# A change to a kernel

A Trainium2 kernel in raw Bass. Each change is traced through the code before it is run; then its result is given, and at the end why.

## The inputs

From the reference program:

~~~python
kernel_name = 'mk_conv_seq_d4_conv_nchw256_r2_39f99b'
~~~

The reference program's inputs, by name, type and shape:

~~~text
x: float32 [32, 128, 32, 32]
L0_conv_weight: float32 [4, 4, 32]
L0_conv_bias: float32 [4, 32]
L1_conv_ln_w: float32 [128]
L1_conv_ln_b: float32 [128]
L1_conv_W_in: float32 [512, 128]
L1_conv_conv_w: float32 [256, 4]
L1_conv_conv_b: float32 [256]
L1_conv_W_x: float32 [40, 256]
L1_conv_W_dt: float32 [256, 8]
L1_conv_b_dt: float32 [256]
L1_conv_A_log: float32 [256, 16]
L1_conv_Dp: float32 [256]
L1_conv_W_out: float32 [128, 256]
L2_conv_Wq: float32 [128, 128]
L2_conv_bq: float32 [128]
L2_conv_Wk: float32 [128, 128]
L2_conv_bk: float32 [128]
L2_conv_Wv: float32 [128, 128]
L2_conv_bv: float32 [128]
L2_conv_gamma: float32 [1]
L3_conv_theta_w: float32 [64, 128]
L3_conv_phi_w: float32 [64, 128]
L3_conv_conv_w: float32 [128, 128]
L3_conv_gamma: float32 [128]
L3_conv_beta: float32 [128]
~~~

## The kernel

This version passes the check below. Parts that the changes do not touch are left out, as marked.

~~~python
from contextlib import ExitStack
import concourse.bass as bass
from concourse import mybir
NB, C, HH, WW = 32, 128, 32, 32
L = HH * WW
F = C // 4
DI = 2 * C
NH = DI // C
NS = 16
KC = 4
DR = C // 16
CH = 512
NCH = L // CH
BCR = 2 * NS
NROW = 3 * BCR
TB = L // 128
HD = C // 2
STEPS = NCH * NS
TILES = TB
GT = 2
NG = 2 * TILES // GT
GL = GT * 128
EPS0, EPS_LN, EPS_BN = 1e-5, 1e-5, 1e-5
def build(nc, x, w0, b0, ln_w, ln_b, w_in, conv_w, conv_b, w_x, w_dt, b_dt, a_log, dp, w_out,
          w_q, b_q, w_k, b_k, w_v, b_v, gam, th_w, ph_w, cv_w, bn_g, bn_b, out):
    fp32, bf16 = mybir.dt.float32, mybir.dt.bfloat16
    ALU = mybir.AluOpType
    ACT = mybir.ActivationFunctionType
    AX = mybir.AxisListType.X
    ctx = ExitStack()
    with ctx:
        def sb(name, shape, dt=fp32):
            return ctx.enter_context(nc.sbuf_tensor(name, shape, dt))
        def pb(name, shape):
            return ctx.enter_context(nc.psum_tensor(name, shape, fp32))
        def sem(name):
            return ctx.enter_context(nc.semaphore(name))
        x2_dram = nc.dram_tensor("x2_scratch", [NB, C, L], fp32).ap()
        f_dram = nc.dram_tensor("f_scratch", [NB, C, L], fp32).ap()
        ident = sb("ident", [128, 128])
        mask32 = sb("mask32", [128, 32])
        sel = sb("sel", [128, BCR, 128], bf16)
        cent = sb("cent", [128, 128])
        avg = sb("avg", [128, 128])
        m0 = sb("m0", [128, 128])
# ... lines 46 to 88 left out
        bc = sb("bc", [128, L], bf16)
        mid = sb("mid", [128, CH], bf16)
        da = sb("da", [128, 2, NH, CH])
        dbu = sb("dbu", [128, 2, NH, CH])
        hs = sb("hs", [128, 2, NH, CH])
        hlast = sb("hlast", [128, NS, NH])
        cs = sb("cs", [128, 2, CH])
        pa = sb("pa", [128, 2, NH, CH])
        pc = sb("pc", [128, NH, CH])
        x1 = sb("x1", [128, L])
        x1g = sb("x1g", [128, L])
        qa = sb("qa", [128, L])
        ka = sb("ka", [128, L])
# ... lines 102 to 114 left out
        SLOTS = len(fbuf)
        ROUNDS = NB // (2 * SLOTS)
        psE = pb("psE", [128, 2, CH])
        psY = pb("psY", [128, NH, CH])
        psR = pb("psR", [128, CH])
        psT = pb("psT", [128, 2, CH])
        psA = pb("psA", [128, CH])
        def flat(t):
            return t[:, :, :].rearrange("p a n -> p (a n)")
        def split(t):
            return flat(t).rearrange("p (j n) -> p j n", j=TB)
        S = {}
        def s(name):
            if name not in S:
                S[name] = sem(name)
            return S[name]
        for name in ("weights_in", "consts_made", "setup_chain", "mean0", "stats_chain", "stats_act",
                     "st_centred", "st_turned", "st_copied", "st_gram",
                     "x_in", "xr_in0", "xr_in1", "x2_out", "f_out", "fin_chain", "fin_act", "pe_setup",
                     "fscaled", "fsum"):
            s(name)
        for k in range(4):
            s(f"xl{k}")
        for k in range(SLOTS):
            s(f"fl{k}")
            s(f"out{k}")
        PER = dict(
            cent_mm=NCH, xcen_ok=NCH, sq_ok=NCH, var_mm=NCH, lnv_ok=NCH, rs_ok=NCH, xn_ok=NCH,
            xi_mm=2 * NCH, xi_ok=2 * NCH, tap0=2 * NCH, conv=2 * (KC - 1) * NCH, z_mm=2 * NCH, z_ok=2 * NCH, xc_ok=2 * NCH,
            dbl_mm=NCH, dt_ok=NCH, hi_ok=NCH, r1_ok=NCH, midb_ok=NCH, mid_ok=NCH, r2_ok=NCH, low_ok=NCH,
            dpre_mm=2 * NCH, sp_abs=2 * NCH, sp_relu=2 * NCH, sp_exp=2 * NCH, sp_ln=2 * NCH,
            delta_ok=2 * NCH, du_ok=2 * NCH,
            b_mm=STEPS, c_mm=STEPS, dbu_ok=STEPS, c_ok=STEPS, da_ok=2 * STEPS, h_ok=2 * STEPS,
            hlast_ok=NS, prod=STEPS, pair=STEPS // 2, pair_mm=STEPS // 2, g_ok=NCH,
            x1_mm=NCH, x1_ok=NCH, x1g_ok=NCH,
            q_mm=1, k_mm=2, v_mm=2, q_ok=1, k_ok=2, v_ok=2,
            e_mm=16, nm_ok=16, p_ok=16, turn=32, pt_ok=32, rinv_ok=16, pn_ok=16, av_mm=NG,
            out_ok=NG, bn_ok=NG // 2,
        )
        for name in PER:
            s(name)
        def wait(eng, name, b, k):
            value = b * PER[name] + k
            if isinstance(value, int) and value <= 0:
                return
            eng.wait_ge(S[name], value)
        def at(eng, name, value):
            if isinstance(value, int) and value <= 0:
                return
            eng.wait_ge(S[name], value)
        PARAMS = [
# ... lines 166 to 176 left out
        TILE_AT = [6, 7, 11, 12, 13, 14, 15, 16]
        TILE_STEP = {16 * m + TILE_AT[t]: (m, t) for m in range(2) for t in range(TILES)}
        LATE = 4
        AT_C, AT_X, AT_Z, AT_P = 2, 5, 9, 11
        AT_R, AT_Q, AT_V = 3, 4, 6
        def cols(c):
            return slice(c * CH, (c + 1) * CH)
        mark = {}
        with nc.Block() as block:
            @block.gpsimd
            def _(pool):
                n = [0]
                def link(ins):
                    n[0] += 1
                    ins.then_inc(S["consts_made"], 1)
                    pool.wait_ge(S["consts_made"], n[0])
                link(pool.memset(ident[:, :], 0.0))
                link(pool.affine_select(out=ident[:, :], in_=ident[:, :], compare_op=ALU.not_equal, fill=1.0,
# ... lines 195 to 204 left out
                def front(fb, fc, r):
                    h = {AT_P + 3: 0, AT_P + 4: 1}.get(r)
                    if h is not None:
                        i = 2 * fc + h + 1
                        wait(pool, "sp_relu", fb, i)
                        wait(pool, "sp_ln", fb, i)
                        pool.tensor_tensor(delta[:, h, cols(fc)], delta[:, h, cols(fc)], sp_l[:, h, :], ALU.add
                                           ).then_inc(S["delta_ok"], 1)
                        wait(pool, "delta_ok", fb, i)
                        wait(pool, "xc_ok", fb, i)
                        wait(pool, "x1_mm", fb - 1, fc + 1)
                        pool.tensor_tensor(du[:, h, cols(fc)], delta[:, h, cols(fc)], xc[:, h, cols(fc)], ALU.mult
                                           ).then_inc(S["du_ok"], 1)
                def products(b, k):
                    pair, sl = k // 2, k % 2
                    wait(pool, "h_ok", b, 2 * k + 2)
                    wait(pool, "c_ok", b, k + 1)
                    c_all = cs[:, sl, :].unsqueeze(1).to_broadcast([128, NH, CH])
                    if k % 2 == 0:
                        wait(pool, "pair_mm", b, pair - 1)
                        pool.tensor_tensor(pa[:, pair % 2, :, :], hs[:, sl, :, :], c_all, ALU.mult
                                           ).then_inc(S["prod"], 1)
                    else:
                        wait(pool, "pair", b, pair)
                        pool.tensor_tensor(pc[:, :, :], hs[:, sl, :, :], c_all, ALU.mult
                                           ).then_inc(S["prod"], 1)
                    if k < NS:
                        pool.tensor_copy(hlast[:, k, :], hs[:, sl, :, CH - 1]).then_inc(S["hlast_ok"], 1)
                    if k % 2 == 1:
                        wait(pool, "prod", b, k + 1)
                        pool.tensor_tensor(pa[:, pair % 2, :, :], pa[:, pair % 2, :, :], pc[:, :, :], ALU.add
                                           ).then_inc(S["pair"], 1)
                def image(b, scan, more):
                    for c in range(NCH):
                        for r in range(NS):
                            if c == 0 and scan:
                                front(b, 1, r)
                            if c == 1 and more:
                                front(b + 1, 0, r)
                            if scan:
                                products(b, NS * c + r)
# ... lines 246 to 253 left out
            def _(dve):
# ... lines 255 to 259 left out
                def link(ins, name="stats_chain"):
                    n[0] += 1
                    ins.then_inc(S[name], 1)
                    dve.wait_ge(S[name], n[0])
# ... lines 264 to 272 left out
                def stat(m):
                    for q in range(2):
                        at(dve, "st_turned", 2 * m + q + 1)
                        at(dve, "st_gram", 2 * m + q - 1)
                        dve.tensor_copy(turned[q], psT[:, q, :]).then_inc(S["st_copied"], 1)
# ... lines 278 to 292 left out
                def cov(i, j):
                    return q0[:, 5 * i + j:5 * i + j + 1]
                def mean(i):
                    return q0[:, 5 * i + 4:5 * i + 5]
                def low(i, j):
                    return q0[:, 20 + 4 * i + j:21 + 4 * i + j]
                def inv(i, j):
                    return q0[:, 36 + 4 * i + j:37 + 4 * i + j]
                def mix(k, i):
                    return q0[:, 52 + 4 * k + i:53 + 4 * k + i]
# ... lines 303 to 350 left out
                def front(fb, fc, r):
# ... lines 352 to 358 left out
                    if r == AT_Z + 2:
                        wait(dve, "r1_ok", fb, fc + 1)
                        dve.tensor_copy(mid[2 * BCR:NROW, :], rem[2 * BCR:NROW, 0, :]).then_inc(S["mid_ok"], 1)
                    if r == AT_Z + 3:
                        wait(dve, "mid_ok", fb, fc + 1)
                        dve.tensor_tensor(rem[2 * BCR:NROW, 1, :], rem[2 * BCR:NROW, 0, :], mid[2 * BCR:NROW, :],
                                          ALU.subtract).then_inc(S["r2_ok"], 1)
                    if r == AT_Z + 4:
                        wait(dve, "r2_ok", fb, fc + 1)
                        dve.tensor_copy(bc[2 * BCR:NROW, cols(fc)], rem[2 * BCR:NROW, 1, :]).then_inc(S["low_ok"], 1)
                def normed(fb, fc):
                    wait(dve, "rs_ok", fb, fc + 1)
                    wait(dve, "xcen_ok", fb, fc + 1)
                    dve.tensor_tensor(xn[:, :], xcen[:, :], rstd[:, :], ALU.mult).then_inc(S["xn_ok"], 1)
                def rows(fb, fc):
                    wait(dve, "dbl_mm", fb, fc + 1)
                    dve.tensor_copy(dts[NROW:NROW + DR, :], psE[NROW:NROW + DR, 0, :]).then_inc(S["dt_ok"], 1)
                    wait(dve, "hi_ok", fb, fc + 1)
                    dve.tensor_tensor(rem[0:NROW, 0, :], psE[0:NROW, 0, :], bc[0:NROW, cols(fc)], ALU.subtract
                                      ).then_inc(S["r1_ok"], 1)
                def inputs(b, k):
                    ch, sl = k // NS, k % 2
                    wait(dve, "b_mm", b, k + 1)
                    if k % NS == 0:
                        wait(dve, "du_ok", b, NH * (ch + 1))
                    wait(dve, "h_ok", b, 2 * (k - 1))
                    dve.tensor_tensor(dbu[:, sl, :, :], psR[:, :].unsqueeze(1).to_broadcast([128, NH, CH]),
                                      du[:, :, cols(ch)], ALU.mult).then_inc(S["dbu_ok"], 1)
                def scans(b, k):
                    ch, n_ = divmod(k, NS)
                    sl = k % 2
                    wait(dve, "prod", b, k - 1)
                    wait(dve, "hlast_ok", b, min(k - 1, NS))
                    if ch:
                        wait(dve, "hlast_ok", b, n_ + 1)
                    wait(dve, "dbu_ok", b, k + 1)
                    for h in range(NH):
                        wait(dve, "da_ok", b, 2 * k + h + 1)
                        dve.tensor_tensor_scan(hs[:, sl, h, :], da[:, sl, h, :], dbu[:, sl, h, :],
                                               hlast[:, n_, h:h + 1] if ch else 0.0, ALU.mult, ALU.add
                                               ).then_inc(S["h_ok"], 1)
                def gate(b, ch):
                    wait(dve, "pair_mm", b, NS // 2 * (ch + 1))
                    dve.tensor_tensor(g[:, :, cols(ch)], psY[:, :, :], sz[:, :, cols(ch)], ALU.mult
                                      ).then_inc(S["g_ok"], 1)
                def normalise(a, o):
                    if o - 1 in TILE_STEP:
                        m, t = TILE_STEP[o - 1]
                        i = TILES * m + t
                        sl = i % 2
                        wait(dve, "p_ok", a, i + 1)
                        dve.reciprocal(rinv[:, sl:sl + 1], rsum[:, sl:sl + 1]).then_inc(S["rinv_ok"], 1)
                        wait(dve, "rinv_ok", a, i + 1)
                        dve.tensor_scalar(p[:, sl, :], p[:, sl, :], rinv[:, sl:sl + 1], None, ALU.mult
                                          ).then_inc(S["pn_ok"], 1)
                def query(a):
                    wait(dve, "q_mm", a, 1)
                    dve.tensor_scalar(qa[:, :], flat(psE), c_bq, None, ALU.add).then_inc(S["q_ok"], 1)
                def row_max(a, o):
                    if o in TILE_STEP:
                        m, t = TILE_STEP[o]
                        i = TILES * m + t
                        wait(dve, "e_mm", a, i + 1)
                        wait(dve, "p_ok", a, i - 1)
                        dve.tensor_reduce(nm[:, i % 2:i % 2 + 1], flat(psE), AX, ALU.max, negate=True
                                          ).then_inc(S["nm_ok"], 1)
# ... lines 425 to 444 left out
                def image(b, scan, more, att, late):
                    for c in range(NCH):
                        for r in range(NS):
                            k = NS * c + r
                            now = [(b - 1, k)] if att else []
                            if late and k < LATE:
                                now.append((b - 2, 2 * NS + k))
                            if scan:
                                inputs(b, k)
                            front_of = (b, 1) if c == 0 and scan else (b + 1, 0) if c == 1 and more else None
                            if front_of and r == AT_C + 3:
                                normed(*front_of)
                            if front_of and r == AT_Z + 2:
                                rows(*front_of)
                            for a, o in now:
                                normalise(a, o)
                            if att and k == 2:
                                gate(b - 1, 1)
                            if scan and k == NS + 2:
                                gate(b, 0)
                            if front_of and r == AT_Z:
                                front(*front_of, r)
                            if scan:
                                scans(b, k)
                            if att and k == AT_Q + 1:
                                query(b - 1)
                            if front_of and r != AT_Z:
                                front(*front_of, r)
                            for a, o in now:
                                row_max(a, o)
                                attended(a, o)
# ... lines 476 to 497 left out
                def fin(i):
                    for k in range(SLOTS):
                        at(dve, "fscaled", i * SLOTS + k + 1)
                        dve.tensor_tensor(fbuf[k], fbuf[k], xbuf[k], ALU.add).then_inc(S["fsum"], 1)
# ... lines 502 to 505 left out
            def _(act):
# ... lines 507 to 511 left out
                def centre(i, k):
                    n = i * 4 + k
                    at(act, f"xl{k}", (i + 1) * 16)
                    at(act, "st_turned", 2 * (n - 1))
                    act.activation(centred[k % 2][:, :], slots[k][:, :], ACT.Identity, bias=c_nshift,
                                   accum_out=sums[:, bass.ds(n, 1)]).then_inc(S["st_centred"], 1)
# ... lines 518 to 526 left out
                def front(fb, fc, r):
# ... lines 528 to 532 left out
                    if r == AT_C + 2:
                        wait(act, "var_mm", fb, fc + 1)
                        act.activation(lnv[:, :], psE[:, 0, :], ACT.Ln, bias=c_v).then_inc(S["lnv_ok"], 1)
                        wait(act, "lnv_ok", fb, fc + 1)
                        act.activation(rstd[:, :], lnv[:, :], ACT.Exp, scale=-0.5).then_inc(S["rs_ok"], 1)
# ... lines 538 to 549 left out
                    if r == AT_Z:
                        for h in range(NH):
                            wait(act, "conv", fb, (KC - 1) * (NH * fc + h + 1))
                            act.activation(xc[:, h, cols(fc)], xc[:, h, cols(fc)], ACT.Silu).then_inc(S["xc_ok"], 1)
                        for h in range(NH):
                            wait(act, "z_mm", fb, 2 * fc + h + 1)
                            act.activation(sz[:, h, cols(fc)], psT[:, h, :], ACT.Silu, bias=c_wb[:, NH + h:NH + h + 1]
                                           ).then_inc(S["z_ok"], 1)
                    if r == AT_Z + 1:
                        wait(act, "dbl_mm", fb, fc + 1)
                        act.activation(bc[0:NROW, cols(fc)], psE[0:NROW, 0, :], ACT.Copy).then_inc(S["hi_ok"], 1)
                        act.preload_act_table_set("natural_log_exp_and_others")
                    if r in (AT_P, AT_P + 1):
                        h = r - AT_P
                        wait(act, "dpre_mm", fb, 2 * fc + h + 1)
                        act.activation(sp_e[:, h, :], psT[:, h, :], ACT.Abs, bias=c_bdt[:, h:h + 1]
                                       ).then_inc(S["sp_abs"], 1)
                        act.activation(delta[:, h, cols(fc)], psT[:, h, :], ACT.Relu, bias=c_bdt[:, h:h + 1]
# ... lines 568 to 574 left out
                def middle(fb, fc):
                    wait(act, "r1_ok", fb, fc + 1)
                    act.activation(bc[BCR:2 * BCR, cols(fc)], rem[BCR:2 * BCR, 0, :], ACT.Copy).then_inc(S["midb_ok"], 1)
                def decay(b, k):
                    ch, n = divmod(k, NS)
                    for h in range(NH):
                        if n == 0:
                            wait(act, "delta_ok", b, NH * ch + h + 1)
                        wait(act, "h_ok", b, 2 * (k - 2) + h + 1)
                        act.activation(da[:, k % 2, h, :], delta[:, h, cols(ch)], ACT.Exp,
                                       scale=neg_a[:, h, n:n + 1]).then_inc(S["da_ok"], 1)
                def c_row(b, k):
                    wait(act, "c_mm", b, k + 1)
                    wait(act, "prod", b, k - 1)
                    act.activation(cs[:, k % 2, :], psR[:, :], ACT.Copy).then_inc(S["c_ok"], 1)
                def turned_out(a, o):
                    if o - 1 in TILE_STEP:
                        m, t = TILE_STEP[o - 1]
                        i = TILES * m + t
                        for q in range(2):
                            wait(act, "turn", a, 2 * i + q + 1)
                            if t % GT == 0:
                                wait(act, "av_mm", a, i // GT - 1)
                            act.activation(pt[:, i // GT % 2, 4 * q:4 * q + 4, 128 * (t % GT):128 * (t % GT) + 128],
                                           psT[:, q, :].rearrange("p (j i) -> p j i", j=4), ACT.Copy
                                           ).then_inc(S["pt_ok"], 1)
                def key(a, m):
                    wait(act, "k_mm", a, m + 1)
                    if m == 0:
                        act.activation(ka[:, :], flat(psT), ACT.Identity, bias=c_bk).then_inc(S["k_ok"], 1)
                    else:
                        act.activation(ka[:, :], flat(psT), ACT.Copy).then_inc(S["k_ok"], 1)
                def value(a, m):
                    wait(act, "v_mm", a, m + 1)
                    act.activation(va[:, :, :], split(psT), ACT.Copy).then_inc(S["v_ok"], 1)
                def residual(b, ch):
                    wait(act, "x1_mm", b, ch + 1)
                    act.activation(x1[:, cols(ch)], psE[:, 1, :], ACT.Identity, bias=c_c0).then_inc(S["x1_ok"], 1)
                    wait(act, "out_ok", b - 1, NG // 4 * (ch + 1))
                    act.activation(x1g[:, cols(ch)], psE[:, 1, :], ACT.Identity, bias=c_c0g).then_inc(S["x1g_ok"], 1)
                def numer(a, o):
                    if o in TILE_STEP:
                        m, t = TILE_STEP[o]
                        i = TILES * m + t
                        wait(act, "nm_ok", a, i + 1)
                        wait(act, "turn", a, 2 * (i - 1))
                        act.activation(p[:, i % 2, :], flat(psE), ACT.Exp, bias=nm[:, i % 2:i % 2 + 1],
                                       accum_out=rsum[:, i % 2:i % 2 + 1]).then_inc(S["p_ok"], 1)
                BEFORE_DECAY = (AT_C + 2, AT_Z + 1, AT_P + 1)
                def image(b, scan, more, att, late):
                    for c in range(NCH):
                        for r in range(NS):
                            k = NS * c + r
                            now = [(b - 1, k)] if att else []
                            if late and k < LATE:
                                now.append((b - 2, 2 * NS + k))
                            front_of = (b, 1) if c == 0 and scan else (b + 1, 0) if c == 1 and more else None
                            if att and r == AT_Q + 1:
                                key(b - 1, c)
                            if scan:
                                c_row(b, k)
                            if att and r == AT_V + 1:
                                value(b - 1, c)
                            for a, o in now:
                                if r == 1:
                                    turned_out(a, o)
                            if front_of and r in BEFORE_DECAY:
                                front(*front_of, r)
                            if scan and (k < STEPS - 1 or more):
                                decay(*((b, k + 1) if k < STEPS - 1 else (b + 1, 0)))
                            if att and k == AT_R:
                                residual(b - 1, 1)
                            if scan and k == NS + AT_R:
                                residual(b, 0)
                            if front_of and r not in BEFORE_DECAY and r != AT_P:
                                front(*front_of, r)
                            if front_of and r == AT_Z + 2:
                                middle(*front_of)
                            for a, o in now:
                                if r != 1:
                                    turned_out(a, o)
                            for a, o in now:
                                numer(a, o)
                            if front_of and r == AT_P:
                                front(*front_of, r)
# ... lines 660 to 674 left out
                def images(dram, i, k):
                    return dram[bass.ds(2 * (i * SLOTS + k), 2), :, :].rearrange("a c l -> c a l")
                def fin(i):
                    for k in range(SLOTS):
                        at(act, f"fl{k}", 32 * (i + 1))
                        act.activation(fbuf[k], fbuf[k], ACT.Identity, bias=c_t, scale=c_s).then_inc(S["fscaled"], 1)
                        if k:
                            store(i, k - 1)
                    store(i, SLOTS - 1)
                def store(i, k):
                    at(act, "fsum", i * SLOTS + k + 1)
                    act.dma_start(images(out, i, k), fbuf[k]).then_inc(S[f"out{k}"], 16)
# ... lines 687 to 690 left out
            def _(pe):
                def mm(dst, lhsT, rhs, start=True, stop=True):
                    return pe.matmul(dst, lhsT, rhs, start=start, stop=stop)
                def wide(dst, lhsT, rhs, rows=128):
                    for c in range(NCH):
                        last = mm(dst[0:rows, c, :], lhsT, rhs[:, c * CH:(c + 1) * CH])
                    return last
# ... lines 698 to 702 left out
                def st_turn(m, k, q):
                    at(pe, "st_centred", m + 1)
                    at(pe, "st_copied", 2 * (m - 1) + q + 1)
                    for j in range(4):
                        last = pe.transpose(psT[:, q, 128 * j:128 * j + 128],
                                            centred[k][:, (4 * q + j) * 128:(4 * q + j + 1) * 128], ident[:, :])
                    last.then_inc(S["st_turned"], 1)
                def st_gram(m, q, start=False, stop=False):
                    at(pe, "st_copied", 2 * m + q + 1)
                    for j in range(4):
                        blk = turned[q][:, 128 * j:128 * j + 128]
                        last = mm(psR[:, 0:128], blk, blk, start=start and j == 0, stop=stop and j == 3)
                    last.then_inc(S["st_gram"], 1)
                def stat(m, k, start=False):
                    for q in range(2):
                        st_turn(m + 1, 1 - k, q)
                        st_gram(m, q, start=start and q == 0)
# ... lines 720 to 736 left out
                pe.transpose(psY[:, 1, 0:128], m0[:, :], ident[:, :])
                mm(psY[:, 0, 0:1], m0[:, :], c_mean).then_inc(S["pe_setup"], 1)
                pe.wait_ge(S["stats_chain"], mark["m0_rows"])
                mm(psT[:, 0, 0:128], m0_rows[:, :], cent[:, :])
                mm(psT[:, 1, 0:1], cent[:, :], c_c0).then_inc(S["pe_setup"], 1)
                pe.wait_ge(S["stats_chain"], mark["m0_done"])
                def front(what, fb, fc, att):
                    if what == "centre":
                        at(pe, "x_in", 16 * (fb + 1))
                        wait(pe, "sp_relu", fb, 2 * fc)
                        if att:
                            wait(pe, "pt_ok", *att["turned7"])
                        mm(psT[:, 0, :], m0c[:, :], xin[:, cols(fc)]).then_inc(S["cent_mm"], 1)
                    if what == "gates":
                        if att:
# ... lines 752 to 754 left out
                        for h in range(NH):
                            mm(psT[:, h, :], w_in_t[:, DI + C * h:DI + C * h + C], xn[:, :]).then_inc(S["z_mm"], 1)
                    if what == "steps":
                        wait(pe, "dt_ok", fb, fc + 1)
                        wait(pe, "z_ok", fb, 2 * fc + 2)
                        for h in range(NH):
                            mm(psT[:, h, :], w_dt_t[NROW:NROW + DR, C * h:C * h + C], dts[NROW:NROW + DR, :]
                               ).then_inc(S["dpre_mm"], 1)
                    if what == "variance":
                        wait(pe, "sq_ok", fb, fc + 1)
                        if att:
                            wait(pe, "p_ok", *att["tile7"])
                        mm(psE[:, 0, :], avg[:, :], sq[:, :]).then_inc(S["var_mm"], 1)
                    if what == "inner":
                        wait(pe, "xn_ok", fb, fc + 1)
                        if att:
                            wait(pe, "k_ok", *att["k"])
                        for h in range(NH):
                            mm(psT[:, h, :], w_in_t[:, C * h:C * h + C], xn[:, :]).then_inc(S["xi_mm"], 1)
                    if what == "rows":
                        wait(pe, "xc_ok", fb, 2 * fc + 2)
                        if att:
                            wait(pe, "p_ok", *att["tile1"])
                        for h in range(NH):
                            last = mm(psE[0:NROW + DR, 0, :], w_x_t[:, h, :], xc[:, h, cols(fc)],
                                      start=(h == 0), stop=(h == NH - 1))
                        last.then_inc(S["dbl_mm"], 1)
                def b_row(b, k):
                    ch, n_ = divmod(k, NS)
                    if n_ == 0:
                        wait(pe, "low_ok", b, ch + 1)
                        wait(pe, "midb_ok", b, ch + 1)
                    wait(pe, "c_ok", b, k)
                    mm(psR[:, :], sel[0:NROW, n_, :], bc[0:NROW, cols(ch)]).then_inc(S["b_mm"], 1)
                def c_row(b, k):
                    ch, n_ = divmod(k, NS)
                    wait(pe, "dbu_ok", b, k + 1)
                    mm(psR[:, :], sel[0:NROW, NS + n_, :], bc[0:NROW, cols(ch)]).then_inc(S["c_mm"], 1)
                def sum_states(b, k):
                    pr, h = k // 2 - 1, k % 2
                    ch, q = divmod(pr, NS // 2)
                    if q == 0 and h == 0:
                        wait(pe, "g_ok", b, ch)
                    wait(pe, "pair", b, pr + 1)
                    last = mm(psY[:, h, :], ident[:, :], pa[:, pr % 2, h, :], start=(q == 0), stop=(q == NS // 2 - 1))
                    if h == 1:
                        last.then_inc(S["pair_mm"], 1)
                def skip_term(b, ch, h):
                    wait(pe, "xc_ok", b, NH * ch + h + 1)
                    mm(psY[:, h, :], dp_diag[:, h, :], xc[:, h, cols(ch)], start=False, stop=False)
                def residual(b, ch, front, late):
                    wait(pe, "g_ok", b, ch + 1)
                    at(pe, f"xr_in{ch}", 16 * (b + 1))
                    if late:
                        wait(pe, "p_ok", *late)
                    mm(psE[:, 1, :], m0[:, :], xres[:, cols(ch)], stop=False)
                    for h in range(NH):
                        last = mm(psE[:, 1, :], w_out_t[:, h, :], g[:, h, cols(ch)], start=False, stop=(h == NH - 1))
                    last.then_inc(S["x1_mm"], 1)
                def energy(a, m, t, front, scan):
# ... lines 815 to 818 left out
                        wait(pe, "k_ok", a, m + 1)
                        if m == 1 and front:
                            wait(pe, "lnv_ok", front[0], front[1] + 1)
                        if m == 1 and scan:
                            wait(pe, "x1g_ok", a + 1, 1)
                    if t == 2 and front:
                        for name in ("hi_ok", "dt_ok", "r1_ok"):
                            wait(pe, name, front[0], front[1] + 1)
                    wait(pe, "p_ok", a, i)
                    for c in range(NCH):
                        last = mm(psE[:, c, :], queries[:, 128 * t:128 * t + 128], ka[:, cols(c)])
                    last.then_inc(S["e_mm"], 1)
                def turn(a, m, t, front):
# ... lines 832 to 843 left out
                def values(a, m, t, half):
                    i = (TILES * m + t) // GT
                    if half == 0:
                        wait(pe, "out_ok", a, i)
                    wait(pe, "pt_ok", a, 2 * GT * (i + 1) - 1 + half)
                    for j in range(TB // 2 * half, TB // 2 * (half + 1)):
                        last = mm(psA[:, 0:GL], va[:, j, :], pt[:, i % 2, j, :], start=(j == 0), stop=(j == TB - 1))
                    if half:
                        last.then_inc(S["av_mm"], 1)
                def project(a, m, c, front, other):
# ... lines 854 to 864 left out
                    if m == 0:
                        if c == 0 and front:
                            wait(pe, "lnv_ok", front[0], front[1] + 1)
                        if c == 1:
                            wait(pe, "x1g_ok", a, NCH)
                        last = mm(psE[:, c, :], w_q_t[:, :], x1[:, cols(c)])
                        if c == NCH - 1:
                            last.then_inc(S["q_mm"], 1)
                def project_values(a, m, front):
                    if front:
                        wait(pe, "xi_ok", front[0], 2 * front[1] + 2)
                    wait(pe, "k_ok", a, m + 1)
                    src, w = ((x1, w_v_t), (x2, cv_t))[m]
                    for j in range(TB):
                        last = mm(split(psT)[:, j, :], src[:, 128 * j:128 * j + 128], w[:, :])
                    last.then_inc(S["v_mm"], 1)
                ORDER = [
# ... lines 882 to 898 left out
                FRONT = ("centre", "variance", "inner", "gates", "rows", "steps")
                def image(b, scan, more, att, late):
                    for c in range(NCH):
                        if c == 0:
                            front_of = (b, 1) if scan else None
                            old = (b - 2, 1) if late else None
                        else:
                            front_of = (b + 1, 0) if more else None
                            old = (b - 1, 0) if att else None
                        beside = {}
                        if old:
                            beside.update(turned7=(old[0], 16 * old[1] + 16), tile7=(old[0], 8 * old[1] + 8))
                        if att:
                            beside.update(k=(b - 1, c + 1), turned1=(b - 1, 16 * c + 4), tile1=(b - 1, 8 * c + 2))
                        for r in range(NS):
                            k = NS * c + r
                            now = [(b - 1, k)] if att else []
                            if late and k < LATE:
                                now.append((b - 2, 2 * NS + k))
                            need = beside if (old if r in (AT_C, AT_R) else att) else None
                            def work(names):
                                for what in names.split():
                                    if what in FRONT:
                                        if front_of:
                                            front(what, *front_of, need)
                                    elif what == "add":
                                        if scan and k >= 2:
                                            sum_states(b, k)
                                        elif att and k < 2:
                                            sum_states(b - 1, STEPS + k)
                                    elif what in ("skip0", "skip1"):
                                        if scan:
                                            skip_term(b, c, int(what == "skip1"))
                                    elif what == "residual":
                                        if att and c == 0:
                                            residual(b - 1, 1, front_of, (b - 2, 16) if late else None)
                                        if scan and c == 1:
                                            residual(b, 0, front_of, (b - 1, 8) if att else None)
                                    elif what in ("project0", "project1"):
                                        if att:
                                            project(b - 1, c, int(what == "project1"), front_of, late if c == 0 else scan)
                                    elif what == "project_values":
                                        if att:
                                            project_values(b - 1, c, front_of)
                                    for a, o in now:
                                        if what == "energy" and o in TILE_STEP:
                                            energy(a, *TILE_STEP[o], front_of, scan)
                                        if what == "turn" and o - 1 in TILE_STEP:
                                            turn(a, *TILE_STEP[o - 1], front_of)
                                        for half in range(2):
                                            last_tile = o - 2 - (half if what == "weigh" else 0)
                                            if (what == "weigh" or what == "weigh_rest" and half) and last_tile in TILE_STEP and TILE_STEP[last_tile][1] % GT == GT - 1:
                                                values(a, *TILE_STEP[last_tile], half)
                            before, between, after = ORDER[r]
                            work(before)
                            if scan:
                                c_row(b, k)
                            work(between)
                            if scan and (k < STEPS - 1 or more):
                                b_row(*((b, k + 1) if k < STEPS - 1 else (b + 1, 0)))
                            work(after)
                for what in FRONT:
                    front(what, 0, 0, None)
# ... lines 962 to 970 left out
            def _(sp):
                for dst, src in PARAMS:
                    sp.dma_start(dst, src).then_inc(S["weights_in"], 16)
                def load_stat(i, k):
                    at(sp, "st_centred", i * 4 + k - 3)
                    sp.dma_start(slots[k][:, :], x[bass.ds(i * 4 + k, 1), :, :].rearrange("a c l -> c (a l)")
                                 ).then_inc(S[f"xl{k}"], 16)
# ... lines 978 to 982 left out
                at(sp, "st_centred", NB)
                def load_x(b):
                    sp.dma_start(xin[:, :], x[bass.ds(b, 1), :, :].rearrange("a c l -> c (a l)")).then_inc(S["x_in"], 16)
                def load_residual(b, c):
                    sp.dma_start(xres[:, cols(c)], x[bass.ds(b, 1), :, cols(c)].rearrange("a c l -> c (a l)")
                                 ).then_inc(S[f"xr_in{c}"], 16)
                def image(b, scan, more, att, late):
                    if late:
                        wait(sp, "bn_ok", b - 2, NG // 2)
                        sp.dma_start(f_dram[bass.ds(b - 2, 1), :, :].rearrange("a c l -> c (a l)"), fa[:, :]
                                     ).then_inc(S["f_out"], 16)
                    if att and scan:
                        wait(sp, "x1_mm", b - 1, 2)
                        load_residual(b, 1)
                    if more:
                        wait(sp, "cent_mm", b, 2)
                        load_x(b + 1)
                    if scan:
                        wait(sp, "x1_mm", b, 1)
                        if more:
                            load_residual(b + 1, 0)
                    if att:
                        wait(sp, "out_ok", b - 1, NG // 2)
                        sp.dma_start(x2_dram[bass.ds(b - 1, 1), :, :].rearrange("a c l -> c (a l)"), x2[:, :]
                                     ).then_inc(S["x2_out"], 16)
                def images(dram, i, k):
                    return dram[bass.ds(2 * (i * SLOTS + k), 2), :, :].rearrange("a c l -> c a l")
                def load_fin(i):
                    for k in range(SLOTS):
                        at(sp, f"out{k}", 16 * i)
                        sp.dma_start(fbuf[k], images(f_dram, i, k)).then_inc(S[f"fl{k}"], 16)
                        sp.dma_start(xbuf[k], images(x2_dram, i, k)).then_inc(S[f"fl{k}"], 16)
                load_x(0)
                load_residual(0, 0)
                load_residual(0, 1)
                image(0, True, True, False, False)
                image(1, True, True, True, False)
                with sp.Fori(2, NB - 1) as b:
                    image(b, True, True, True, True)
                image(NB - 1, True, False, True, True)
                wait(sp, "x1_mm", NB, 0)
                at(sp, "f_out", 16 * 2 * SLOTS)
                at(sp, "x2_out", 16 * 2 * SLOTS)
# ... lines 1026 to 1034 left out
def kernel(x, L0_conv_weight, L0_conv_bias, L1_conv_ln_w, L1_conv_ln_b, L1_conv_W_in, L1_conv_conv_w, L1_conv_conv_b,
# ... lines 1036 to 1041 left out
    def col(v):
        return np.asarray(v).reshape(C, 1)
    def halves(v):
        v = np.asarray(v).reshape(NH, C, -1).transpose(1, 0, 2)
        return v
# ... lines 1047 to 1059 left out
    aps = {k: nc.dram_tensor(k, v.shape, mybir.dt.from_np(v.dtype), kind="ExternalInput").ap() for k, v in arrays.items()}
    out = nc.dram_tensor("out", (NB, C, L), mybir.dt.float32, kind="ExternalOutput").ap()
# ... lines 1062 to 1065 left out
~~~

## The check

Each version is built for the chip and then run in the instruction-level simulator with its race detector on. The run must end, and the outputs must be finite and agree with the reference within bounds. A version can fail by a data race, a semaphore race, a deadlock, NaN or inf, wrong values, a read of memory that it has not written, or a refusal by the build. The simulator fills memory that was never written with NaN and refuses most reads of bytes that still belong to an earlier tile.

## Change 1, to the kernel above

~~~diff
--- before.py
+++ after.py
@@ -20,6 +20,7 @@
 GT = 2
 NG = 2 * TILES // GT
 GL = GT * 128
+RING = 4
 EPS0, EPS_LN, EPS_BN = 1e-5, 1e-5, 1e-5
 def build(nc, x, w0, b0, ln_w, ln_b, w_in, conv_w, conv_b, w_x, w_dt, b_dt, a_log, dp, w_out,
           w_q, b_q, w_k, b_k, w_v, b_v, gam, th_w, ph_w, cv_w, bn_g, bn_b, out):
@@ -36,6 +37,7 @@
         def sem(name):
             return ctx.enter_context(nc.semaphore(name))
         x2_dram = nc.dram_tensor("x2_scratch", [NB, C, L], fp32).ap()
+        c_dram = nc.dram_tensor("c_scratch", [NCH, NS, CH], fp32).ap()
         f_dram = nc.dram_tensor("f_scratch", [NB, C, L], fp32).ap()
         ident = sb("ident", [128, 128])
         mask32 = sb("mask32", [128, 32])
@@ -92,7 +94,8 @@
         dbu = sb("dbu", [128, 2, NH, CH])
         hs = sb("hs", [128, 2, NH, CH])
         hlast = sb("hlast", [128, NS, NH])
-        cs = sb("cs", [128, 2, CH])
+        cs = sb("cs", [128, RING, 2, CH])
+        crow = sb("crow", [BCR, CH])
         pa = sb("pa", [128, 2, NH, CH])
         pc = sb("pc", [128, NH, CH])
         x1 = sb("x1", [128, L])
@@ -131,8 +134,10 @@
         for name in ("weights_in", "consts_made", "setup_chain", "mean0", "stats_chain", "stats_act",
                      "st_centred", "st_turned", "st_copied", "st_gram",
                      "x_in", "xr_in0", "xr_in1", "x2_out", "f_out", "fin_chain", "fin_act", "pe_setup",
-                     "fscaled", "fsum"):
+                     "fscaled", "fsum", "c_stored"):
             s(name)
+        for k in range(RING):
+            s(f"cl{k}")
         for k in range(4):
             s(f"xl{k}")
         for k in range(SLOTS):
@@ -141,10 +146,10 @@
         PER = dict(
             cent_mm=NCH, xcen_ok=NCH, sq_ok=NCH, var_mm=NCH, lnv_ok=NCH, rs_ok=NCH, xn_ok=NCH,
             xi_mm=2 * NCH, xi_ok=2 * NCH, tap0=2 * NCH, conv=2 * (KC - 1) * NCH, z_mm=2 * NCH, z_ok=2 * NCH, xc_ok=2 * NCH,
-            dbl_mm=NCH, dt_ok=NCH, hi_ok=NCH, r1_ok=NCH, midb_ok=NCH, mid_ok=NCH, r2_ok=NCH, low_ok=NCH,
+            dbl_mm=NCH, dt_ok=NCH, hi_ok=NCH, crow_ok=NCH, r1_ok=NCH, midb_ok=NCH, mid_ok=NCH, r2_ok=NCH, low_ok=NCH,
             dpre_mm=2 * NCH, sp_abs=2 * NCH, sp_relu=2 * NCH, sp_exp=2 * NCH, sp_ln=2 * NCH,
             delta_ok=2 * NCH, du_ok=2 * NCH,
-            b_mm=STEPS, c_mm=STEPS, dbu_ok=STEPS, c_ok=STEPS, da_ok=2 * STEPS, h_ok=2 * STEPS,
+            b_mm=STEPS, dbu_ok=STEPS, da_ok=2 * STEPS, h_ok=2 * STEPS,
             hlast_ok=NS, prod=STEPS, pair=STEPS // 2, pair_mm=STEPS // 2, g_ok=NCH,
             x1_mm=NCH, x1_ok=NCH, x1g_ok=NCH,
             q_mm=1, k_mm=2, v_mm=2, q_ok=1, k_ok=2, v_ok=2,
@@ -218,8 +223,8 @@
                 def products(b, k):
                     pair, sl = k // 2, k % 2
                     wait(pool, "h_ok", b, 2 * k + 2)
-                    wait(pool, "c_ok", b, k + 1)
-                    c_all = cs[:, sl, :].unsqueeze(1).to_broadcast([128, NH, CH])
+                    at(pool, f"cl{pair % RING}", (b * (STEPS // 2 // RING) + pair // RING + 1) * 16)
+                    c_all = cs[:, pair % RING, sl, :].unsqueeze(1).to_broadcast([128, NH, CH])
                     if k % 2 == 0:
                         wait(pool, "pair_mm", b, pair - 1)
                         pool.tensor_tensor(pa[:, pair % 2, :, :], hs[:, sl, :, :], c_all, ALU.mult
@@ -558,6 +563,8 @@
                     if r == AT_Z + 1:
                         wait(act, "dbl_mm", fb, fc + 1)
                         act.activation(bc[0:NROW, cols(fc)], psE[0:NROW, 0, :], ACT.Copy).then_inc(S["hi_ok"], 1)
+                        at(act, "c_stored", (fb * NCH + fc) * 16)
+                        act.activation(crow[:, :], psE[0:BCR, 0, :], ACT.Copy).then_inc(S["crow_ok"], 1)
                         act.preload_act_table_set("natural_log_exp_and_others")
                     if r in (AT_P, AT_P + 1):
                         h = r - AT_P
@@ -583,10 +590,6 @@
                         wait(act, "h_ok", b, 2 * (k - 2) + h + 1)
                         act.activation(da[:, k % 2, h, :], delta[:, h, cols(ch)], ACT.Exp,
                                        scale=neg_a[:, h, n:n + 1]).then_inc(S["da_ok"], 1)
-                def c_row(b, k):
-                    wait(act, "c_mm", b, k + 1)
-                    wait(act, "prod", b, k - 1)
-                    act.activation(cs[:, k % 2, :], psR[:, :], ACT.Copy).then_inc(S["c_ok"], 1)
                 def turned_out(a, o):
                     if o - 1 in TILE_STEP:
                         m, t = TILE_STEP[o - 1]
@@ -631,8 +634,6 @@
                             front_of = (b, 1) if c == 0 and scan else (b + 1, 0) if c == 1 and more else None
                             if att and r == AT_Q + 1:
                                 key(b - 1, c)
-                            if scan:
-                                c_row(b, k)
                             if att and r == AT_V + 1:
                                 value(b - 1, c)
                             for a, o in now:
@@ -784,12 +785,8 @@
                     if n_ == 0:
                         wait(pe, "low_ok", b, ch + 1)
                         wait(pe, "midb_ok", b, ch + 1)
-                    wait(pe, "c_ok", b, k)
+                    wait(pe, "dbu_ok", b, k)
                     mm(psR[:, :], sel[0:NROW, n_, :], bc[0:NROW, cols(ch)]).then_inc(S["b_mm"], 1)
-                def c_row(b, k):
-                    ch, n_ = divmod(k, NS)
-                    wait(pe, "dbu_ok", b, k + 1)
-                    mm(psR[:, :], sel[0:NROW, NS + n_, :], bc[0:NROW, cols(ch)]).then_inc(S["c_mm"], 1)
                 def sum_states(b, k):
                     pr, h = k // 2 - 1, k % 2
                     ch, q = divmod(pr, NS // 2)
@@ -822,7 +819,7 @@
                         if m == 1 and scan:
                             wait(pe, "x1g_ok", a + 1, 1)
                     if t == 2 and front:
-                        for name in ("hi_ok", "dt_ok", "r1_ok"):
+                        for name in ("hi_ok", "crow_ok", "dt_ok", "r1_ok"):
                             wait(pe, name, front[0], front[1] + 1)
                     wait(pe, "p_ok", a, i)
                     for c in range(NCH):
@@ -951,8 +948,6 @@
                                                 values(a, *TILE_STEP[last_tile], half)
                             before, between, after = ORDER[r]
                             work(before)
-                            if scan:
-                                c_row(b, k)
                             work(between)
                             if scan and (k < STEPS - 1 or more):
                                 b_row(*((b, k + 1) if k < STEPS - 1 else (b + 1, 0)))
@@ -986,7 +981,29 @@
                 def load_residual(b, c):
                     sp.dma_start(xres[:, cols(c)], x[bass.ds(b, 1), :, cols(c)].rearrange("a c l -> c (a l)")
                                  ).then_inc(S[f"xr_in{c}"], 16)
+                def store_c(b, ch):
+                    wait(sp, "crow_ok", b, ch + 1)
+                    if ch == 0:
+                        at(sp, f"cl{(STEPS // 4 - 1) % RING}", (b - 1) * (STEPS // 2 // RING) * 16 + 2 * 16)
+                    else:
+                        at(sp, f"cl{(STEPS // 2 - 1) % RING}", b * (STEPS // 2 // RING) * 16)
+                    sp.dma_start(c_dram[ch, :, :], crow[NS:BCR, :]).then_inc(S["c_stored"], 16)
+                def load_c(b, pair):
+                    ch, q = divmod(pair, NS // 2)
+                    if q == 0:
+                        at(sp, "c_stored", (b * NCH + ch + 1) * 16)
+                    wait(sp, "prod", b, 2 * (pair - RING) + 2)
+                    sp.dma_start(cs[:, pair % RING, :, :].rearrange("p a n -> p (a n)"),
+                                 c_dram[ch:ch + 1, 2 * q:2 * q + 2, :].rearrange("c a n -> c (a n)").to_broadcast([128, 2 * CH])
+                                 ).then_inc(S[f"cl{pair % RING}"], 16)
                 def image(b, scan, more, att, late):
+                    def ahead(*pairs):
+                        for pair in pairs:
+                            if scan and pair < STEPS // 2:
+                                load_c(b, pair)
+                            elif scan and more:
+                                load_c(b + 1, pair - STEPS // 2)
+                    ahead(2, 3, 4)
                     if late:
                         wait(sp, "bn_ok", b - 2, NG // 2)
                         sp.dma_start(f_dram[bass.ds(b - 2, 1), :, :].rearrange("a c l -> c (a l)"), fa[:, :]
@@ -997,6 +1014,10 @@
                     if more:
                         wait(sp, "cent_mm", b, 2)
                         load_x(b + 1)
+                    ahead(5, 6)
+                    if scan:
+                        store_c(b, 1)
+                    ahead(7, 8, 9, 10, 11, 12)
                     if scan:
                         wait(sp, "x1_mm", b, 1)
                         if more:
@@ -1005,6 +1026,10 @@
                         wait(sp, "out_ok", b - 1, NG // 2)
                         sp.dma_start(x2_dram[bass.ds(b - 1, 1), :, :].rearrange("a c l -> c (a l)"), x2[:, :]
                                      ).then_inc(S["x2_out"], 16)
+                    ahead(13, 14)
+                    if more:
+                        store_c(b + 1, 0)
+                    ahead(15, 16, 17)
                 def images(dram, i, k):
                     return dram[bass.ds(2 * (i * SLOTS + k), 2), :, :].rearrange("a c l -> c a l")
                 def load_fin(i):
@@ -1015,6 +1040,9 @@
                 load_x(0)
                 load_residual(0, 0)
                 load_residual(0, 1)
+                store_c(0, 0)
+                load_c(0, 0)
+                load_c(0, 1)
                 image(0, True, True, False, False)
                 image(1, True, True, True, False)
                 with sp.Fori(2, NB - 1) as b:
~~~

### Trace

1. Hunks in order.
- `RING = 4`.
- New DRAM `c_dram` [2, 16, 512] fp32.
- `cs` grows to [128, 4, 2, 512]; new `crow` [32, 512].
- New semaphores `c_stored`, `cl0..cl3`.
- `PER` gains `crow_ok` (2 per image) and loses `c_mm`, `c_ok`.
- Pool `products` waits on `cl{pair % 4}` and reads `cs[:, pair % RING, sl, :]`.
- ACT at `AT_Z + 1` waits on `c_stored` and copies `psE[0:32, 0, :]` to `crow`.
- ACT `c_row` and its call are removed.
- PE `b_row` waits on `dbu_ok` k instead of `c_ok` k; PE `c_row` and its call are removed.
- `energy` also waits on `crow_ok`.
- SP gains `store_c`, `load_c`, `ahead` calls and a prologue.

2. Space. `cs` goes from 4096 to 16384 bytes per partition and `crow` adds 2048, so 14336 bytes more. Lines 46 to 88 and 102 to 114 are left out, so the total cannot be formed.

3. Ring counts. `STEPS = 32`, 16 pairs per image, 4 loads per slot per image. Load order: prologue (0,0), (0,1); each image loads pairs 2 to 15, then (b+1,0), (b+1,1). Pool, b=0 pair 0: `cl0 >= 16`. Pair 5: `cl1 >= 32`, the second load to slot 1. Pair 15: `cl3 >= 64`. For b=1 pair 0: `cl0 >= 80`, the fifth load. Each count names the right load.

4. Slot reuse. `wait(sp, "prod", b, 2 * (pair - RING) + 2)`: pair 4 needs `prod >= 2`, the two products of pair 0, the last readers of slot 0. Load (1,0) needs 32 - 6 = 26, pairs 0 to 12 of image 0, and pair 12 used slot 0. Those products came after Pool's wait on the previous load of that slot, so each `cl` semaphore has one DMA in flight and the increments are ordered with the waits.

5. `crow` and `c_stored`. ACT waits `(fb*2+fc)*16` before overwriting `crow`: 0 for (0,0), 16 for (0,1), 32 for (1,0), each the previous store's completion. The store waits on `crow_ok` fc+1. Stores are therefore serial. `load_c` with `q == 0` waits (b*2+ch+1)*16: 16 for (0,0), 32 for (0,8), 48 for (1,0); later pairs are issued by SP after that wait. Read after write on `c_dram` holds.

6. Deadlock? `store_c(b,1)` follows `ahead(5, 6)`, which needs `prod` b,6, and waits for ACT's copy at c=0, r=10. On the printed lines the engines up to step 10 need at most pairs 0 to 5, already loaded. Earlier SP waits (`bn_ok` b-2, `x1_mm` b-1,2 at k=3, `cent_mm` b,2 at r=2) are met with pairs 0 to 4 loaded. `ahead(7..12)` ends needing `prod` 18; `x1_mm` b,1 comes at k=19 and `out_ok` b-1,4 near steps 18 to 20, with pairs to 12 (k=25) loaded. `store_c(b+1,0)` needs ACT at k=26 with pairs to 14 loaded. No cycle appears. The `ORDER` table is left out.

7. `psR` after removing `c_row`. On the printed lines, readers are now only DVE `inputs`. `b_row(b,k)` waits on `dbu_ok` k, the read for step k-1, and `inputs` waits on `b_mm` k+1. The bank alternates between PE and DVE under those two waits.

8. Values. `psE` rows 16 to 31 go to `c_dram[ch]`, matching the old `sel[.., NS + n_, :]` if rows 0 to 31 hold B then C; the contents of `sel` and `w_x_t` are left out. Load (b,pair) takes rows 2q, 2q+1 and `sl` selects state k % 16. The source broadcast is legal: the Trainium skill, "DMA: Bandwidth & Descriptors", allows a source to repeat.

9. Overwrite of `c_dram[ch]` while old loads read it? `store_c(b,0)` waits on `cl3 >= (b-1)*64 + 32`, load (b-1,7); `store_c(b,1)` waits on `cl3 >= b*64`, load (b-1,15). Those waits name only the loads of pairs 7 and 15; the loads of pairs 4 to 6 or 12 to 14 are on other semaphores. SP's `prod` waits cover them: before `store_c(b,1)`, load (b,6) waited for `prod` b,6, after all products of image b-1, each following its load. Before `store_c(b+1,0)`, load (b,14) waited for `prod` b,22, covering pairs 0 to 10. Closed by those waits.

10. The new PSUM read. ACT at r=10 issues the `bc` copy (`hi_ok`), then `act.activation(crow[:, :], psE[0:BCR, 0, :], ...)` (`crow_ok`). Who else reads that bank and quadrant 0? DVE `rows` at r=11:
`wait(dve, "hi_ok", fb, fc + 1)` then `dve.tensor_tensor(rem[0:NROW, 0, :], psE[0:NROW, 0, :], ...)`.
This reads partitions 0 to 95 of `psE[:, 0, :]`. Its only guards are `dbl_mm` and `hi_ok`, and `hi_ok` fires on completion of the instruction before the `crow` copy. No printed DVE line waits on `crow_ok`. ACT does not wait on `r1_ok` before the copy; `middle` waits on it afterwards.

11. Is there an indirect order? Before `rows` in step 11, DVE runs `inputs(b,11)`, which waits on `b_mm` 12 and its own `h_ok`. `b_row(b,11)` waits only on `dbu_ok` 11. Formerly it waited on `c_ok`, from ACT, but that wait is gone. On the printed lines, the last ACT-sourced wait on DVE is `da_ok` in `scans(b,10)`, given by `decay(b,10)` at ACT step 9, ahead of the copy. `decay(b,11)` follows the copy but is awaited in `scans(b,11)`, after `rows`. PE step 10 work could wait on ACT, but the `crow_ok` wait sits in `energy` with `t == 2`, step 11, whereas `b_row(b,11)` is issued in step 10. The prologue front (0,0) is in omitted lines; on the printed `rows` nothing orders it there either.

12. Does read against read matter? The Trainium skill, "PSUM — Partial Sum Buffer", states that two engines on one bank and quadrant collide, ScalarE read with VectorE read included. The passing code separates them: the `dts` copy reads partitions 96 to 103, quadrant 3, while the ACT copy covers quadrants 0 to 2, and the `rem` read is held by `hi_ok`. The `crow` copy and the `rem` read both start as soon as `hi_ok` fires, on quadrant 0 of the same bank, unordered.

13. The next PE write to the bank, `energy` at `t == 2`, waits on `crow_ok`, so that side is ordered where a front exists.

14. Weighing. Ring counts, slot reuse, `c_dram` reuse and `psR` close on quoted waits. The unordered ACT and DVE access to bank `psE[:, 0, :]`, quadrant 0, is present at every front, from the first one, on every schedule. A refusal for space would come earlier but cannot be shown from the printed lines. The forecast is a data race, a PSUM bank conflict between the `crow` copy and the `rem` subtraction.

Verdict before the run: it fails with a data race (chance of passing: 20 in 100).

### Result

The version failed with a data race.

~~~text
PsumBankConflict: PSUM bank conflict (core 0): DVE READ(psE) and the earlier Activation READ(psE) both use PSUM bank 0, partitions 0-31, and nothing orders them: the earlier instruction is Activation instruction #52 and engine DVE is only synchronized with Activation instructions through #51.
Prior Instruction I-4189 : ACT Activation out=[dt.float32@crow_set:[[512, 32], [1, 512]]] in=[dt.float32@psE_set:[[1024, 32], [1, 512]], 0, 1, 0] func=ActivationFunctionType.Copy  update:S[crow_ok]++1
Current Instruction I-1485 : DVE TensorTensor wait:S[hi_ok]>=1 out=[dt.float32@rem_set:[[1024, 96], [1, 512]]] in=[dt.float32@psE_set:[[1024, 96], [1, 512]], dt.bfloat16@bc_set:[[1024, 96], [1, 512]]] op=AluOpType.subtract  update:S[r1_ok]++1
~~~

## Trying a fix

Step 10 found this fault. Activation #52, I-4189, is the `crow` copy that updates `crow_ok`; `hi_ok` covers only through #51. I-1485 is the `rem` subtraction in `rows`, on partitions 0-31 of bank 0. DVE needs a `crow_ok` wait there.

~~~diff
--- before.py
+++ after.py
@@ -380,4 +380,5 @@
                     dve.tensor_copy(dts[NROW:NROW + DR, :], psE[NROW:NROW + DR, 0, :]).then_inc(S["dt_ok"], 1)
                     wait(dve, "hi_ok", fb, fc + 1)
+                    wait(dve, "crow_ok", fb, fc + 1)
                     dve.tensor_tensor(rem[0:NROW, 0, :], psE[0:NROW, 0, :], bc[0:NROW, cols(fc)], ALU.subtract
                                       ).then_inc(S["r1_ok"], 1)
~~~

The `rem` read now starts after both ACT reads of `psE`, and whatever waits on `r1_ok` inherits that order. DVE now depends on `c_stored` through ACT, but the previous `crow` store is issued with its loads well before this step, so no cycle appears. The failure came at an early front, so faults in the ring, the broadcast load or orders formerly given by `c_ok` could still show; the printed waits close them. Chance of passing: 76 in 100.

The patched version passed the check.

The pass bears out the cause; the patched version was not run on a chip. It cures the fault by ordering the `rem` subtraction after the `crow` copy, and so also after the `c_stored` wait in front of that copy. The kept `hi_ok` wait covers the `bc` operand. The forecast's "is issued with its loads" is too broad: `ahead(7, 8, 9, 10, 11, 12)` follows `store_c(b, 1)`, so pair 7 loads later; ACT's `c_stored` wait needs only the store.

## Why change 1 failed

The rule is in the message and in the Trainium skill, "PSUM — Partial Sum Buffer": two engines must not access one bank and quadrant at once, even for two reads. In the kernel before the change, ScalarE's one printed read of the `dbl_mm` result in `psE[:, 0, :]` was the copy that increments `hi_ok`, so that wait sufficed. A chip could be harmed too: that page reports status 1004 and mostly wrong read data when such accesses overlap.

The trace in hindsight. Step 10 decided it, and step 12 supplied the read-against-read rule. The end of step 12 is loose: the `crow` copy does not wait on `hi_ok`; it follows the `bc` copy in ACT's program order and, after the first front, also waits on `c_stored`. Step 13 is too broad: image 0 runs with `att` and `late` false, so it issues no `energy` after the prologue front or front (0,1), and the next printed PE write to that bank there is `variance`, which waits only on `sq_ok`, whose producer is left out. Step 6 rested partly on the left-out `ORDER`; step 8 rested on unseen `sel` and `w_x_t`. The failing run settles two doubts: the build accepted the 14336 added bytes, and the prologue front, left open in step 11, is where the conflict came, as `S[hi_ok]>=1` shows. The patched version, with the rest of the change as it was, then passed the whole check.

To carry over. When a change adds a PSUM access after the instruction whose semaphore another engine waits on, check that engine's next access to the same bank and quadrant, reads included. A wait on an earlier access is not enough: the order has to cover the last access there, by a wait on it or on something ordered after it, or the new access has to wait for the other engine's.
